# A change to a kernel

A Trainium2 kernel in Tile. Each change is traced through the code before it is run; then its result is given, and at the end why.

## The inputs

From the reference program:

~~~python
kernel_name = 'mk_conv_preact_d2_conv_nhwc32_825e79'
~~~

The reference program's inputs, by name, type and shape:

~~~text
x: float32 [16, 256, 32, 32]
L0_conv_pos_embedding: float32 [1, 1024, 256]
L0_conv_w_qkv: float32 [256, 384]
L0_conv_w_out: float32 [128, 256]
L0_conv_b_out: float32 [256]
L0_conv_w_ff1: float32 [256, 128]
L0_conv_b_ff1: float32 [128]
L0_conv_w_ff2: float32 [128, 256]
L0_conv_b_ff2: float32 [256]
L0_conv_g1: float32 [256]
L0_conv_beta1: float32 [256]
L0_conv_g2: float32 [256]
L0_conv_beta2: float32 [256]
L1_conv_rel_h: float32 [1, 256, 1, 32]
L1_conv_rel_w: float32 [1, 256, 32, 1]
L1_conv_gate_w: float32 [256, 256, 3]
L1_conv_gate_b: float32 [256]
L1_conv_in_proj_w: float32 [1024, 256]
L1_conv_conv_w: float32 [512, 1, 4]
L1_conv_conv_b: float32 [512]
L1_conv_x_proj_w: float32 [144, 512]
L1_conv_dt_proj_w: float32 [512, 16]
L1_conv_dt_proj_b: float32 [512]
L1_conv_A_log: float32 [512, 64]
L1_conv_D: float32 [512]
L1_conv_out_proj_w: float32 [256, 512]
~~~

## The kernel

This version passes the check below.

~~~python
from contextlib import ExitStack
from itertools import chain
import concourse.bass as bass
import concourse.tile as tile
from concourse import mybir
from concourse._compat import with_exitstack
from concourse.bass import ds, ts
from concourse.masks import make_identity
F32 = mybir.dt.float32
BF16 = mybir.dt.bfloat16
AF = mybir.ActivationFunctionType
ALU = mybir.AluOpType
AX = mybir.AxisListType
PSUM = bass.MemoryType.PSUM
DRAM = bass.MemoryType.DRAM
P = 128
C = 256
KC = C // P
L = 1024
HL = 512
NG = 16
HEADS, DH = 4, 32
INNER = HEADS * DH
NJ = L // P
DI = 512
ND = DI // P
NS = 64
RANK = 16
CONV = 4
TB = 256
NT = L // TB
SLOTS = 32
UNITS = ND * NT * 2 * 8
_COLS = {}
_n = 0
for _name, _w in (
    ("b_out", KC), ("b_ff2", KC), ("g1", KC), ("beta1", KC), ("g2", KC), ("beta2", KC),
    ("b_ff1", 1), ("conv_b", ND), ("dt_b", ND), ("D", ND),
    ("conv_w", ND * CONV), ("rel_h", KC * 32), ("rel_w", KC * 32), ("A_log", ND * NS),
):
    _COLS[_name] = (_n, _w)
    _n += _w
NV = _n
@with_exitstack
def attention_then_scan_kernel(
    ctx: ExitStack,
    tc: tile.TileContext,
    x: bass.AP,
    pos: bass.AP,
    w_qk: bass.AP,
    w_v: bass.AP,
    w_out: bass.AP,
    w_ff1: bass.AP,
    w_ff2: bass.AP,
    w_gate: bass.AP,
    w_in: bass.AP,
    w_x: bass.AP,
    w_dt: bass.AP,
    w_o: bass.AP,
    gate_bias: bass.AP,
    vecs: bass.AP,
    out: bass.AP,
):
    nc = tc.nc
    B = x.shape[0]
    def pool(name, bufs, **kw):
        return ctx.enter_context(tc.tile_pool(name=name, bufs=bufs, **kw))
    const = pool("const", 1)
    wts = pool("wts", 1)
    wide = pool("wide", 8)
    half = pool("half", 4)
    pcp = pool("pcp", 2)
    ptp = pool("ptp", 4)
    small = pool("small", 2)
    dutp = pool("dutp", 5)
    blk = pool("blk", 2)
    hst = pool("hst", 1)
    dram = pool("dram", 2, space=DRAM)
    dram1 = pool("dram1", 1, space=DRAM)
    aps = pool("aps", 4, space=PSUM)
    yps = pool("yps", 1, space=PSUM)
    accp = pool("accp", 1, space=PSUM)
    mm = pool("mm", 2, space=PSUM)
    def psum(name, dims=P):
        return mm.tile([P, HL], F32, name=name, tag="mm")[:dims]
    def work(name, n=L):
        return wide.tile([P, L + 2 + CONV], F32, name=name, tag="wide")[:, :n]
    def hwork(name):
        return half.tile([P, HL], F32, name=name, tag="half")
    def hs(h):
        return ts(h, HL)
    vec = const.tile([P, NV], F32, name="vec")
    nc.sync.dma_start(vec, vecs)
    def col(name, i=0, n=1):
        o, w = _COLS[name]
        assert i + n <= w
        return vec[:, o + i : o + i + n]
    gate_b = const.tile([P, HL], F32, name="gate_b")
    for q in range(2):
        nc.sync.dma_start(gate_b[:, ts(q, C)], gate_bias.partition_broadcast(P))
    ident = const.tile([P, P], F32, name="ident")
    make_identity(nc, ident)
    avg = const.tile([P, P], F32, name="avg")
    nc.vector.memset(avg, 1.0 / C)
    eps = const.tile([P, 1], F32, name="eps")
    nc.vector.memset(eps, 1e-5)
    cwh = const.tile([P, ND * CONV], F32, name="cwh")
    nc.vector.tensor_scalar(cwh, col("conv_w", 0, ND * CONV), 0.5, None, ALU.mult)
    cbh = const.tile([P, ND], F32, name="cbh")
    nc.vector.tensor_scalar(cbh, col("conv_b", 0, ND), 0.5, None, ALU.mult)
    a_neg = work("a_neg", ND * NS)
    nc.scalar.activation(a_neg, col("A_log", 0, ND * NS), AF.Exp)
    nc.vector.tensor_scalar(a_neg, a_neg, -1.0, None, ALU.mult)
    acol = const.tile([P, DI // 2], F32, name="acol")
    for k in range(ND):
        ps = psum("acol_ps")
        for j in range(2):
            nc.tensor.matmul(
                ps[ts(j, NS), :64], a_neg[:, ts(k, NS)], ident[:, j:P:2], start=True, stop=True
            )
        nc.scalar.copy(acol[:, ts(k, 64)], ps[:, :64])
    pick = const.tile([96, 16, 2, NS], BF16, name="pick")
    for p in range(3):
        r = ts(p, 32)
        v = ident[r, r].rearrange("p (i j) -> p i j", j=2)
        nc.vector.tensor_copy(pick[r], v.unsqueeze(3).to_broadcast([32, 16, 2, NS]))
    par = const.tile([P, 2], F32, name="par")
    turn = const.tile([P, 32], F32, name="turn")
    grid = ident.rearrange("p (g r) -> p g r", g=4)
    for j in range(2):
        nc.vector.tensor_reduce(par[:, j : j + 1], grid[:, :, j:16:2], AX.XY, ALU.add)
    nc.vector.tensor_tensor(
        turn.rearrange("p (g c) -> p g c", g=4), grid[:, :, 0:16:2], grid[:, :, 1:16:2], ALU.add
    )
    rel = dram1.tile([C, L], F32, name="rel", tag="rel")
    for k in range(KC):
        t = work("rel_s").rearrange("p (i j) -> p i j", j=32)
        rh = col("rel_h", 32 * k, 32).unsqueeze(1).to_broadcast([P, 32, 32])
        rw = col("rel_w", 32 * k, 32).unsqueeze(2).to_broadcast([P, 32, 32])
        nc.vector.tensor_copy(t, rh)
        nc.vector.tensor_tensor(t, t, rw, ALU.add)
        nc.sync.dma_start(rel[ts(k, P), :], t)
    def weights(*specs):
        w = wts.tile([P, 4672], F32, name="w", tag="w")
        at, views = 0, []
        for src, k in specs:
            n = src.shape[-1]
            if k == 0:
                v = w[: src.shape[0], at : at + n]
                nc.sync.dma_start(v, src)
                at += n
            else:
                v = w[:, at : at + k * n].rearrange("p (k e) -> p k e", k=k)
                nc.sync.dma_start(v, src.rearrange("(k p) e -> p k e", p=P))
                at += k * n
            views.append(v)
        return views
    def grouped(ap):
        return ap.rearrange("p (h g t) -> p h g t", g=NG, t=2)
    def over_group(s):
        return s.unsqueeze(1).unsqueeze(3).to_broadcast([P, L // (2 * NG), NG, 2])
    def group_norm(src, dst):
        def sum_of(part, s, k):
            view = part.rearrange("p (h g t) -> p g h t", g=NG, t=2)
            nc.vector.tensor_reduce(s[:, k, :], view, AX.XY, ALU.add)
        def mean_of(s, name):
            m = psum(f"{name}_ps")[:, :NG]
            for k in range(KC):
                nc.tensor.matmul(m, avg, s[:, k, :], start=(k == 0), stop=(k == KC - 1))
            return m
        per = C / (C * L / NG)
        s = small.tile([P, KC, NG], F32, name="gn_s", tag="gn_s")
        for k in range(KC):
            sum_of(src[k], s, k)
            yield
        m = mean_of(s, "gn_m")
        yield
        nc.vector.tensor_scalar(m, m, per, None, ALU.mult)
        s = small.tile([P, KC, NG], F32, name="gn_q", tag="gn_s")
        for k in range(KC):
            nc.vector.tensor_tensor(grouped(dst[k]), grouped(src[k]), over_group(m), ALU.subtract)
            yield
            q = work("gn_sq")
            nc.scalar.activation(q, dst[k], AF.Square)
            yield
            sum_of(q, s, k)
            yield
        v = mean_of(s, "gn_v")
        yield
        nc.scalar.activation(v, v, AF.Ln, bias=eps, scale=per)
        nc.scalar.activation(v, v, AF.Exp, scale=-0.5)
        yield
        for k in range(KC):
            nc.vector.tensor_tensor(grouped(dst[k]), grouped(dst[k]), over_group(v), ALU.mult)
            yield
    def layer_norm(src, dst, g, b):
        vs = []
        for h in range(2):
            m = psum("ln_m")
            for k in range(KC):
                nc.tensor.matmul(m, avg, src[k][:, hs(h)], start=(k == 0), stop=(k == KC - 1))
            yield
            qs = []
            for k in range(KC):
                d = dst[k][:, hs(h)]
                nc.vector.tensor_tensor(d, src[k][:, hs(h)], m, ALU.subtract)
            yield
            for k in range(KC):
                q = hwork("ln_sq")
                nc.scalar.activation(q, dst[k][:, hs(h)], AF.Square)
                qs.append(q)
            yield
            v = psum("ln_v")
            for k in range(KC):
                nc.tensor.matmul(v, avg, qs[k], start=(k == 0), stop=(k == KC - 1))
            vs.append(v)
            yield
        for v in vs:
            nc.scalar.activation(v, v, AF.Ln, bias=eps)
        for v in vs:
            nc.scalar.activation(v, v, AF.Exp, scale=-0.5)
        yield
        for h in range(2):
            for k in range(KC):
                d = dst[k][:, hs(h)]
                nc.vector.tensor_tensor(d, d, vs[h], ALU.mult)
            yield
        for h in range(2):
            for k in range(KC):
                d = dst[k][:, hs(h)]
                nc.scalar.activation(d, d, AF.Identity, bias=col(b, k), scale=col(g, k))
            yield
    state = [dict() for _ in range(B)]
    def load_x(b, src):
        xs = []
        for k in range(KC):
            t = work("xs")
            nc.sync.dma_start(t, src[ts(k, P), :])
            xs.append(t)
        return xs
    def store(dst, tiles):
        for k, t in enumerate(tiles):
            nc.sync.dma_start(dst[ts(k, P), :], t)
    def attention_layer(b):
        wqk_s, wv_s, wout_s, wff1_s, wff2_s = weights(
            (w_qk, KC), (w_v, KC), (w_out, 1), (w_ff1, KC), (w_ff2, 1)
        )
        xs = load_x(b, x[b])
        tok = load_x(b, pos)
        yield
        gn = [work("gn") for _ in range(KC)]
        yield from group_norm(xs, gn)
        for k in range(KC):
            nc.vector.tensor_tensor(tok[k], tok[k], gn[k], ALU.add)
            yield
        kept = dram.tile([C, L], F32, name="kept", tag="kept")
        store(kept, tok)
        xn = [work("xn") for _ in range(KC)]
        yield from layer_norm(tok, xn, "g1", "beta1")
        vv = []
        for g in range(2):
            t = work("vv").rearrange("p (j h e) -> p j h e", j=NJ // 2, h=HEADS)
            nc.vector.memset(t[:, :, :, DH:], 1.0)
            ps = psum("v_ps").rearrange("p (j e) -> p j e", j=NJ // 2)
            for j in range(NJ // 2):
                for k in range(KC):
                    nc.tensor.matmul(
                        ps[:, j, :], xn[k][:, ts(g * (NJ // 2) + j, P)], wv_s[:, k, :],
                        start=(k == 0), stop=(k == KC - 1),
                    )
            yield
            nc.scalar.copy(t[:, :, :, :DH], ps.rearrange("p j (h d) -> p j h d", h=HEADS))
            vv.append(t)
        def query_key(pair):
            qa, ka = work("qa"), work("ka")
            for e in range(2):
                nc.vector.memset(ka[2 * DH * e + DH : 2 * DH * e + DH + 1], 1.0)
            for hf in range(2):
                ps = psum("qk_ps")
                for k in range(KC):
                    nc.tensor.matmul(
                        ps, wqk_s[:, k, ts(pair, P)], xn[k][:, hs(hf)],
                        start=(k == 0), stop=(k == KC - 1),
                    )
                yield
                for e in range(2):
                    o = 2 * DH * e
                    nc.scalar.activation(
                        qa[o : o + DH, hs(hf)], ps[o : o + DH], AF.Copy, scale=DH**-0.5
                    )
                    nc.scalar.copy(ka[o : o + DH, hs(hf)], ps[o + DH : o + 2 * DH])
            yield
            return qa, ka
        ao = sums = None
        for pair in range(HEADS // 2):
            qa, ka = yield from query_key(pair)
            mx = small.tile([P, 2, NJ, 2], F32, name="mx", tag="mx")
            waiting = []
            def maxima():
                for s, e, c, hf in waiting:
                    nc.vector.tensor_reduce(mx[:, e, c, hf : hf + 1], s, AX.X, ALU.max)
                waiting.clear()
            for c in range(NJ):
                for hf in range(2):
                    maxima()
                    for e in range(2):
                        r = ds(2 * DH * e, DH)
                        s = psum("s_ps")
                        nc.tensor.matmul(s, qa[r, ts(c, P)], ka[r, hs(hf)], start=True, stop=True)
                        waiting.append((s, e, c, hf))
                    yield
            maxima()
            neg = small.tile([P, 2, NJ], F32, name="neg", tag="neg")
            nc.vector.tensor_reduce(neg, mx, AX.X, ALU.max, negate=True)
            yield
            for e in range(2):
                o = 2 * DH * e + DH
                rows = []
                for hf in range(2):
                    row = psum("row_ps", 1)
                    for c in range(NJ // 2):
                        i = hf * (NJ // 2) + c
                        nc.tensor.matmul(
                            row[:, ts(c, P)], neg[:, e, i : i + 1], ident, start=True, stop=True
                        )
                    rows.append(row)
                yield
                for hf in range(2):
                    nc.scalar.copy(qa[o : o + 1, hs(hf)], rows[hf])
                yield
            if pair == 0:
                ao, sums = work("ao"), work("sums")
            for hf in range(2):
                av = accp.tile([P, HL], F32, name="av", tag="av")
                pts = []
                def values(j):
                    for e in range(2):
                        nc.tensor.matmul(
                            av[ts(e, 2 * DH)],
                            vv[j // (NJ // 2)][:, j % (NJ // 2), 2 * pair + e, :], pts[e],
                            start=(j == 0), stop=(j == NJ - 1),
                        )
                    pts.clear()
                for j in range(NJ):
                    if pts:
                        values(j - 1)
                    for e in range(2):
                        r = ds(2 * DH * e, DH + 1)
                        s = psum("st_ps")
                        nc.tensor.matmul(s, ka[r, ts(j, P)], qa[r, hs(hf)], start=True, stop=True)
                        pt = ptp.tile([P, HL], F32, name="pt", tag="pt")
                        nc.scalar.activation(pt, s, AF.Exp)
                        pts.append(pt)
                    yield
                values(NJ - 1)
                yield
                for e in range(2):
                    h, o = 2 * pair + e, 2 * DH * e
                    nc.scalar.copy(ao[ts(h, DH), hs(hf)], av[o : o + DH])
                    nc.scalar.copy(sums[ts(h, DH), hs(hf)], av[o + DH : o + 2 * DH])
                yield
        tok = load_x(b, kept)
        for hf in range(2):
            nc.vector.reciprocal(sums[:, hs(hf)], sums[:, hs(hf)])
            yield
            nc.vector.tensor_tensor(ao[:, hs(hf)], ao[:, hs(hf)], sums[:, hs(hf)], ALU.mult)
            yield
        for hf in range(2):
            outs = []
            for k in range(KC):
                ps = psum("o_ps")
                nc.tensor.matmul(ps, wout_s[:, 0, ts(k, P)], ao[:, hs(hf)], start=True, stop=True)
                outs.append(ps)
            yield
            for k in range(KC):
                t = tok[k][:, hs(hf)]
                nc.vector.scalar_tensor_tensor(t, outs[k], col("b_out", k), t, ALU.add, ALU.add)
            yield
        xs = load_x(b, x[b])
        xn = [work("xn2") for _ in range(KC)]
        yield from layer_norm(tok, xn, "g2", "beta2")
        for k in range(KC):
            nc.vector.tensor_tensor(xs[k], xs[k], tok[k], ALU.add)
            yield
        hdn = work("hdn")
        f1 = []
        for hf in range(2):
            ps = psum("f1_ps")
            for k in range(KC):
                nc.tensor.matmul(
                    ps, wff1_s[:, k, :], xn[k][:, hs(hf)], start=(k == 0), stop=(k == KC - 1)
                )
            f1.append(ps)
            yield
        for hf in range(2):
            nc.scalar.activation(hdn[:, hs(hf)], f1[hf], AF.Gelu, bias=col("b_ff1"))
        yield
        for hf in range(2):
            outs = []
            for k in range(KC):
                ps = psum("f2_ps")
                nc.tensor.matmul(ps, wff2_s[:, 0, ts(k, P)], hdn[:, hs(hf)], start=True, stop=True)
                outs.append(ps)
            yield
            for k in range(KC):
                t = xs[k][:, hs(hf)]
                nc.vector.scalar_tensor_tensor(t, outs[k], col("b_ff2", k), t, ALU.add, ALU.add)
            yield
        state[b]["xs"] = xs
        xr = dram.tile([C, L], F32, name="xr", tag="xr")
        state[b]["xr"] = xr
        store(xr, xs)
    def scan_inputs(b):
        st = state[b]
        wx_s, win_s, wdt_s, wg_s = weights(
            (w_x, ND), (w_in, KC), (w_dt, 0), (w_gate.rearrange("c t o -> c (t o)"), KC)
        )
        wg_s = wg_s.rearrange("p k (t o) -> p k t o", t=3)
        xs = st.pop("xs")
        xp = [work("xp", L + 2) for _ in range(KC)]
        body = [t[:, 1 : L + 1] for t in xp]
        for t in xp:
            nc.vector.memset(t[:, 0:1], 0.0)
            nc.vector.memset(t[:, L + 1 : L + 2], 0.0)
        yield from group_norm(xs, body)
        del xs
        rels = load_x(b, rel)
        yield
        yield
        for k in range(KC):
            nc.vector.tensor_tensor(body[k], body[k], rels[k], ALU.add)
            yield
        del rels
        zs = dram.tile([DI, L], F32, name="zs", tag="zs")
        for d in range(ND):
            z = work("z")
            for hf in range(2):
                ps = psum("z_ps")
                for k in range(KC):
                    nc.tensor.matmul(
                        ps, win_s[:, k, ds(DI + d * P, P)], body[k][:, hs(hf)],
                        start=(k == 0), stop=(k == KC - 1),
                    )
                yield
                t = hwork("z_t")
                nc.scalar.activation(t, ps, AF.Tanh, scale=0.5)
                yield
                nc.vector.scalar_tensor_tensor(z[:, hs(hf)], t, 1.0, ps, ALU.add, ALU.mult)
            nc.sync.dma_start(zs[ts(d, P), :], z)
        gs = dram.tile([C, L], F32, name="gs", tag="gs")
        for o in range(KC):
            g = work("g")
            for hf in range(2):
                ps = psum("g_ps")
                for q in range(2):
                    first = o * HL + hf * 2 + q
                    for i in range(3 * KC):
                        k, t = divmod(i, 3)
                        nc.tensor.matmul(
                            ps[:, ts(q, C)], xp[k][:, ds(first + t, P, 4)], wg_s[:, k, t, :],
                            start=(i == 0), stop=(i == 3 * KC - 1),
                        )
                    yield
                nc.vector.tensor_tensor(ps, ps, gate_b, ALU.add)
                yield
                nc.scalar.activation(g[:, hs(hf)], ps, AF.Tanh, scale=0.5)
            nc.sync.dma_start(gs[ts(o, P), :], g)
        us = []
        ud = dram.tile([DI, L], F32, name="ud", tag="ud")
        for d in range(ND):
            up = work("up", L + CONV - 1)
            nc.vector.memset(up[:, : CONV - 1], 0.0)
            u = work("u")
            last = d * CONV + CONV - 1
            for hf in range(2):
                ps = psum("u_ps")
                for k in range(KC):
                    nc.tensor.matmul(
                        ps, win_s[:, k, ts(d, P)], body[k][:, hs(hf)],
                        start=(k == 0), stop=(k == KC - 1),
                    )
                yield
                nc.scalar.copy(up[:, ds(CONV - 1 + hf * HL, HL)], ps)
                nc.scalar.activation(
                    u[:, hs(hf)], ps, AF.Identity,
                    bias=cbh[:, d : d + 1], scale=cwh[:, last : last + 1],
                )
                yield
            for t in range(CONV - 1):
                i = d * CONV + t
                nc.vector.scalar_tensor_tensor(
                    u, up[:, t : t + L], cwh[:, i : i + 1], u, ALU.mult, ALU.add
                )
                yield
            nc.scalar.activation(up[:, :L], u, AF.Tanh)
            yield
            nc.vector.scalar_tensor_tensor(u, up[:, :L], 1.0, u, ALU.add, ALU.mult)
            us.append(u)
            yield
            nc.sync.dma_start(ud[ts(d, P), :], u)
        del xp, body
        dt, bc = work("dt"), work("bc")
        for hf in range(2):
            for dst, lo, n in ((dt, 0, RANK), (bc, RANK, 2 * NS)):
                ps = psum("x_ps", n)
                for d in range(ND):
                    nc.tensor.matmul(
                        ps, wx_s[:, d, lo : lo + n], us[d][:, hs(hf)],
                        start=(d == 0), stop=(d == ND - 1),
                    )
                yield
                nc.scalar.copy(dst[:n, hs(hf)], ps)
        rows = dram.tile([2 * NS, L], F32, name="rows", tag="rows")
        yield
        nc.sync.dma_start(rows, bc)
        dps = dram.tile([ND * 3 * P, L], BF16, name="dps", tag="dps")
        dus = dram.tile([ND * NT * P, TB], F32, name="dus", tag="dus")
        dpv = dps.rearrange("(k p q) t -> k q p t", p=3, q=P)
        duv = dus.rearrange("(k t h m r) c -> k h r m t c", k=ND, t=NT, h=2, r=4)
        for d in range(ND):
            delta = work("delta")
            pss = []
            for hf in range(2):
                ps = psum("d_ps")
                nc.tensor.matmul(ps, wdt_s[:, ts(d, P)], dt[:RANK, hs(hf)], start=True, stop=True)
                pss.append(ps)
            yield
            es = [hwork("sp_e") for _ in range(2)]
            for e, ps in zip(es, pss):
                nc.scalar.activation(e, ps, AF.Abs, bias=col("dt_b", d))
                nc.scalar.activation(e, e, AF.Exp, scale=-1.0)
                nc.scalar.activation(ps, ps, AF.Relu, bias=col("dt_b", d))
            yield
            ss = [hwork("sp_s") for _ in range(2)]
            for s, e in zip(ss, es):
                nc.vector.tensor_scalar(s, e, 1.0, None, ALU.add)
                nc.vector.scalar_tensor_tensor(e, s, 1.0, e, ALU.subtract, ALU.subtract)
            yield
            for s in ss:
                nc.scalar.activation(s, s, AF.Ln)
            yield
            for hf in range(2):
                nc.vector.tensor_tensor(ss[hf], ss[hf], es[hf], ALU.subtract)
                nc.vector.tensor_tensor(delta[:, hs(hf)], ss[hf], pss[hf], ALU.add)
                yield
            del es, ss, pss
            du = work("du")
            nc.vector.tensor_tensor(du, delta, us[d], ALU.mult)
            yield
            for hh in range(2):
                for r in range(4):
                    at = 64 * hh + 16 * r
                    nc.sync.dma_start(
                        duv[d, hh, r], du[at : at + 16].rearrange("m (t c) -> m t c", t=NT)
                    )
            for hf in range(2):
                pc = pcp.tile([P, 3, HL], BF16, name="pc", tag="pc")
                o = delta[:, hs(hf)]
                nc.scalar.copy(pc[:, 0, :], o)
                yield
                nc.vector.tensor_tensor(o, o, pc[:, 0, :], ALU.subtract)
                yield
                nc.scalar.copy(pc[:, 1, :], o)
                yield
                nc.vector.tensor_tensor(pc[:, 2, :], o, pc[:, 1, :], ALU.subtract)
                yield
                nc.sync.dma_start(dpv[d][:, :, hs(hf)], pc)
        st.update(zs=zs, gs=gs, ud=ud, rows=rows, dps=dps, dus=dus)
        st["ys"] = dram.tile([DI, L], F32, name="ys", tag="ys")
        yield
    def gate_and_store(b):
        st = state[b]
        (wo_s,) = weights((w_o, ND))
        ys = []
        for d in range(ND):
            t = work("y")
            nc.sync.dma_start(t, st["ys"][ts(d, P), :])
            ys.append(t)
        gs, xs = load_x(b, st["gs"]), load_x(b, st["xr"])
        yield
        yield
        for o in range(KC):
            for hf in range(2):
                ps = psum("m_ps")
                for q in range(2):
                    first = o * HL + hf * 2 + q
                    for d in range(ND):
                        nc.tensor.matmul(
                            ps[:, ts(q, C)], ys[d][:, ds(first, P, 4)], wo_s[:, d, :],
                            start=(d == 0), stop=(d == ND - 1),
                        )
                    yield
                g = gs[o][:, hs(hf)]
                nc.vector.scalar_tensor_tensor(g, g, 1.0, ps, ALU.add, ALU.mult)
                t = xs[o][:, hs(hf)]
                nc.vector.scalar_tensor_tensor(t, g, 0.25, t, ALU.mult, ALU.add)
                yield
            nc.sync.dma_start(out[b, ts(o, P), :], xs[o])
        st.clear()
    units = [
        (b, k, t, h, i)
        for b in range(B) for k in range(ND) for t in range(NT) for h in range(2) for i in range(8)
    ]
    blocks, loaded, decays = {}, {}, {}
    now = {}
    def load(n):
        b, k, t, h, i = units[n]
        st = state[b]
        if (h, i) == (0, 0):
            pieces = blk.tile([96, ND, TB], BF16, name="pieces", tag="pieces")
            for p in range(3):
                nc.sync.dma_start(
                    pieces[ts(p, 32)],
                    st["dps"][ds((3 * k + p) * P, P), ts(t, TB)].rearrange("(r q) t -> q r t", q=32),
                )
            bt = blk.tile([P, TB], F32, name="bt", tag="bt")
            ct = blk.tile([P, TB], F32, name="ct", tag="ct")
            for j in range(2):
                nc.sync.dma_start(bt[ts(j, NS)], st["rows"][:NS, ts(t, TB)])
                nc.sync.dma_start(ct[ts(j, NS)], st["rows"][NS:, ts(t, TB)])
            blocks[b, k, t] = {"pieces": pieces, "bt": bt, "ct": ct}
        if (h, i) == (1, 4):
            u = blk.tile([P, TB], F32, name="u_y", tag="u_y")
            z = blk.tile([P, TB], F32, name="z_y", tag="z_y")
            nc.sync.dma_start(u, st["ud"][ts(k, P), ts(t, TB)])
            nc.sync.dma_start(z, st["zs"][ts(k, P), ts(t, TB)])
            blocks[b, k, t].update(u=u, z=z)
        du = dutp.tile([P, 4, TB], F32, name="dub", tag="dub")
        src = st["dus"].rearrange(
            "(k t h i j r) c -> k t h i j (r c)", k=ND, t=NT, h=2, i=8, j=2
        )[k, t, h, i]
        for j in range(2):
            nc.sync.dma_start(
                du[ts(j, NS)].rearrange("p r c -> p (r c)"), src[j : j + 1].partition_broadcast(NS)
            )
        loaded[n] = du
    def inputs(n):
        b, k, t, h, i = units[n]
        bt = blocks[b, k, t]["bt"].unsqueeze(1).to_broadcast([P, 2, TB])
        for r in range(2):
            v = loaded[n][:, ts(r, 2), :]
            nc.gpsimd.tensor_tensor(v, v, bt, ALU.mult)
    def decay(n):
        b, k, t, h, i = units[n]
        pieces = blocks[b, k, t]["pieces"]
        decays[n] = []
        for r in range(2):
            a = aps.tile([P, 2, TB], F32, name="a", tag="a")
            for e in range(2):
                w = pick[:, 8 * e + i].rearrange("p j n -> p (j n)")
                nc.tensor.matmul(a[:, e, :], w, pieces[:, 2 * h + r, :], start=True, stop=True)
            decays[n].append(a)
        for r in range(2):
            for e in range(2):
                q = 64 * k + 32 * h + 16 * r + 8 * e + i
                a = decays[n][r][:, e, :]
                nc.scalar.activation(a, a, AF.Exp, scale=acol[:, q : q + 1])
    def scan(n):
        b, k, t, h, i = units[n]
        if (t, i) == (0, 0):
            now["h", h] = hst.tile([P, SLOTS, TB], F32, name=f"h{h}", tag=f"h{h}")
        hbuf = now["h", h]
        for r in range(2):
            for e in range(2):
                s = 16 * r + 8 * e + i
                hh = hbuf[:, s, :]
                first = hbuf[:, s, TB - 1 : TB] if t else 0.0
                nc.vector.tensor_tensor_scan(
                    hh, decays[n][r][:, e, :], loaded[n][:, 2 * r + e, :], first, ALU.mult, ALU.add
                )
        del decays[n], loaded[n]
    def spread_c(b, k, t):
        if (k, t) == (0, 0):
            now["cd"] = hst.tile([P, TB // 8, P], F32, name="cd", tag="cd")
            nc.gpsimd.memset(now["cd"], 0.0)
        cd = now["cd"]
        ct = blocks[b, k, t]["ct"].rearrange("p (a c) -> p a c", c=8)
        for j in range(2):
            nc.scalar.copy(cd[ts(j, NS), :, j : j + 127 : 18], ct[ts(j, NS)])
    def outputs(b, k, t, h):
        if (t, h) == (0, 0):
            now["yb"] = yps.tile([P, HL], F32, name="yb", tag="yb")
            nc.vector.memset(now["yb"][:, :TB], 0.0)
        cd, yb, hbuf = now["cd"], now["yb"], now["h", h]
        def sums(s):
            for c in range(8):
                for g in range(4):
                    at = 32 * s + 8 * g + c
                    nc.tensor.matmul(
                        yb[32 * g : 32 * g + 16, ts(s, SLOTS)],
                        cd[:, at // 8, ts(at % 8, 16)], hbuf[:, :, at],
                        start=(c == 0), stop=(c == 7),
                    )
        for s in range(5):
            sums(s)
            yield
        sums(5)
        sums(6)
        yield
        sums(7)
        y2 = blk.tile([P, 2 * TB], F32, name="y2", tag="y2")
        for j in range(2):
            nc.scalar.activation(
                y2[:, j : 2 * TB : 2], yb[:, :TB], AF.Identity, scale=par[:, j : j + 1]
            )
        yield
        own = ts(h, 64)
        for s in range(8):
            nc.tensor.matmul(
                yb[own, ds(TB + 32 * s, 32)], y2[:, ts(s, 64)], turn, start=True, stop=True
            )
        yield
        u, z = blocks[b, k, t]["u"], blocks[b, k, t]["z"]
        nc.vector.scalar_tensor_tensor(
            u[own], u[own], col("D", k)[own], yb[own, TB:], ALU.mult, ALU.add
        )
        if h == 1:
            nc.vector.tensor_tensor(u, u, z, ALU.mult)
            nc.sync.dma_start(state[b]["ys"][ts(k, P), ts(t, TB)], u)
            del blocks[b, k, t]
    def prepare(b):
        return chain(attention_layer(b), scan_inputs(b))
    steps = sum(1 for _ in prepare(0))
    AHEAD = 4
    for n in range(AHEAD):
        load(n)
    for n in range(2):
        inputs(n)
        decay(n)
    running = []
    side, left = iter(()), 0.0
    for n, (b, k, t, h, i) in enumerate(units):
        at = n % UNITS
        if at == 0:
            parts, total = [], 0
            if b > 0:
                parts.append(gate_and_store(b - 1))
                total += 15
            if b + 1 < B:
                parts.append(prepare(b + 1))
                total += steps
            side = chain(*parts)
            rate, due = total / (UNITS - 22), 0.0
        if at == UNITS - AHEAD:
            for _ in side:
                pass
        if n + AHEAD < len(units):
            load(n + AHEAD)
        if n + 2 < len(units):
            inputs(n + 2)
        for g in list(running):
            if next(g, g) is g:
                running.remove(g)
        if i == 0 and n > 0:
            g = outputs(*units[n - 1][:4])
            next(g)
            running.append(g)
        if (h, i) == (0, 7):
            spread_c(b, k, t)
        if at >= 12:
            due += rate
            while due >= 1.0:
                next(side, None)
                due -= 1.0
        scan(n)
        if n + 2 < len(units):
            decay(n + 2)
    for g in running:
        for _ in g:
            pass
    for _ in outputs(*units[-1][:4]):
        pass
    for _ in gate_and_store(B - 1):
        pass
def kernel(**inputs):
    import numpy as np
    import concourse.bacc as bacc
    from concourse.bass_utils import run_bass_kernel_spmd
    a0 = {k[8:]: np.asarray(v) for k, v in inputs.items() if k.startswith("L0_conv_")}
    a1 = {k[8:]: np.asarray(v) for k, v in inputs.items() if k.startswith("L1_conv_")}
    x = np.asarray(inputs["x"])
    B = x.shape[0]
    def by_part(v, k):
        return v.reshape(k, P, -1).transpose(1, 0, 2).reshape(P, -1)
    qkv = a0["w_qkv"].reshape(C, 3, HEADS, DH)
    parts = {
        "b_out": by_part(a0["b_out"], KC), "b_ff2": by_part(a0["b_ff2"], KC),
        "g1": by_part(a0["g1"], KC), "beta1": by_part(a0["beta1"], KC),
        "g2": by_part(a0["g2"], KC), "beta2": by_part(a0["beta2"], KC),
        "b_ff1": by_part(a0["b_ff1"], 1),
        "conv_b": by_part(a1["conv_b"], ND), "dt_b": by_part(a1["dt_proj_b"], ND),
        "D": by_part(a1["D"], ND), "conv_w": by_part(a1["conv_w"], ND),
        "rel_h": by_part(a1["rel_h"], KC), "rel_w": by_part(a1["rel_w"], KC),
        "A_log": by_part(a1["A_log"], ND),
    }
    arrays = {
        "x": x.reshape(B, C, L),
        "pos": a0["pos_embedding"][0].T,
        "w_qk": qkv[:, :2].transpose(0, 2, 1, 3).reshape(C, 2 * INNER),
        "w_v": qkv[:, 2].reshape(C, INNER),
        "w_out": a0["w_out"],
        "w_ff1": a0["w_ff1"],
        "w_ff2": a0["w_ff2"],
        "w_gate": a1["gate_w"].transpose(1, 2, 0),
        "w_in": a1["in_proj_w"].T,
        "w_x": a1["x_proj_w"].T,
        "w_dt": a1["dt_proj_w"].T,
        "w_o": a1["out_proj_w"].T,
        "gate_bias": a1["gate_b"][None],
        "vecs": np.concatenate([parts[n] for n in _COLS], axis=1),
    }
    arrays = {f"in_{k}_dram": np.ascontiguousarray(v) for k, v in arrays.items()}
    nc = bacc.Bacc("TRN2", target_bir_lowering=False, num_devices=1)
    args = [
        nc.dram_tensor(k, v.shape, mybir.dt.from_np(v.dtype), kind="ExternalInput").ap()
        for k, v in arrays.items()
    ]
    args.append(nc.dram_tensor("out_0_dram", (B, C, L), F32, kind="ExternalOutput").ap())
    with tile.TileContext(nc) as tc:
        attention_then_scan_kernel(tc, *args)
    r = run_bass_kernel_spmd(nc, [arrays], core_ids=[0])
    return r.results[0]["out_0_dram"].reshape(x.shape)
~~~

## The check

Each version is built for the chip and then run in the instruction-level simulator with its race detector on. The run must end, and the outputs must be finite and agree with the reference within bounds. A version can fail by a data race, a semaphore race, a deadlock, NaN or inf, wrong values, a read of memory that it has not written, or a refusal by the build. The simulator fills memory that was never written with NaN and refuses most reads of bytes that still belong to an earlier tile. Tile gives a tile its slot at its first write; tiles of one tag take their slots in the order in which the code first writes them, while other ready work may be reordered; a deadlock over slots is found when the kernel is built.

## Change 1, to the kernel above

~~~diff
--- before.py
+++ after.py
@@ -69,7 +69,7 @@
     wts = pool("wts", 1)
     wide = pool("wide", 8)
     half = pool("half", 4)
-    pcp = pool("pcp", 2)
+    pcp = pool("pcp", 1)
     ptp = pool("ptp", 4)
     small = pool("small", 2)
     dutp = pool("dutp", 5)
@@ -116,22 +116,22 @@
         ps = psum("acol_ps")
         for j in range(2):
             nc.tensor.matmul(
-                ps[ts(j, NS), :64], a_neg[:, ts(k, NS)], ident[:, j:P:2], start=True, stop=True
+                ps[ts(j, NS), :64].rearrange("p (h s) -> p h s", h=2), a_neg[:, ts(k, NS)],
+                ident.rearrange("p (h j s) -> p h j s", h=2, j=2)[:, :, j], start=True, stop=True,
             )
         nc.scalar.copy(acol[:, ts(k, 64)], ps[:, :64])
     pick = const.tile([96, 16, 2, NS], BF16, name="pick")
     for p in range(3):
         r = ts(p, 32)
-        v = ident[r, r].rearrange("p (i j) -> p i j", j=2)
+        v = ident[r, r].rearrange("p (j i) -> p i j", j=2)
         nc.vector.tensor_copy(pick[r], v.unsqueeze(3).to_broadcast([32, 16, 2, NS]))
-    par = const.tile([P, 2], F32, name="par")
-    turn = const.tile([P, 32], F32, name="turn")
+    turn = const.tile([P, 4, 32], F32, name="turn")
+    nc.vector.memset(turn, 0.0)
     grid = ident.rearrange("p (g r) -> p g r", g=4)
-    for j in range(2):
-        nc.vector.tensor_reduce(par[:, j : j + 1], grid[:, :, j:16:2], AX.XY, ALU.add)
-    nc.vector.tensor_tensor(
-        turn.rearrange("p (g c) -> p g c", g=4), grid[:, :, 0:16:2], grid[:, :, 1:16:2], ALU.add
-    )
+    for e in range(2):
+        for j in range(2):
+            v = turn[:, 2 * e + j].rearrange("p (g c e) -> p g c e", g=4, e=2)[:, :, :, e]
+            nc.vector.tensor_copy(v, grid[:, :, 2 * e + j : 16 : 4])
     rel = dram1.tile([C, L], F32, name="rel", tag="rel")
     for k in range(KC):
         t = work("rel_s").rearrange("p (i j) -> p i j", j=32)
@@ -515,8 +515,8 @@
         nc.sync.dma_start(rows, bc)
         dps = dram.tile([ND * 3 * P, L], BF16, name="dps", tag="dps")
         dus = dram.tile([ND * NT * P, TB], F32, name="dus", tag="dus")
-        dpv = dps.rearrange("(k p q) t -> k q p t", p=3, q=P)
-        duv = dus.rearrange("(k t h m r) c -> k h r m t c", k=ND, t=NT, h=2, r=4)
+        dpv = dps.rearrange("(k p j s h q) t -> k h j q s p t", k=ND, p=3, j=2, h=2, q=2)
+        duv = dus.rearrange("(k t d) c -> k d t c", k=ND, t=NT)
         for d in range(ND):
             delta = work("delta")
             pss = []
@@ -547,24 +547,21 @@
             du = work("du")
             nc.vector.tensor_tensor(du, delta, us[d], ALU.mult)
             yield
-            for hh in range(2):
-                for r in range(4):
-                    at = 64 * hh + 16 * r
-                    nc.sync.dma_start(
-                        duv[d, hh, r], du[at : at + 16].rearrange("m (t c) -> m t c", t=NT)
-                    )
+            nc.sync.dma_start(duv[d], du.rearrange("d (t c) -> d t c", t=NT))
+            pc = pcp.tile([P, 3, L], BF16, name="pc", tag="pc")
             for hf in range(2):
-                pc = pcp.tile([P, 3, HL], BF16, name="pc", tag="pc")
                 o = delta[:, hs(hf)]
-                nc.scalar.copy(pc[:, 0, :], o)
-                yield
-                nc.vector.tensor_tensor(o, o, pc[:, 0, :], ALU.subtract)
-                yield
-                nc.scalar.copy(pc[:, 1, :], o)
-                yield
-                nc.vector.tensor_tensor(pc[:, 2, :], o, pc[:, 1, :], ALU.subtract)
-                yield
-                nc.sync.dma_start(dpv[d][:, :, hs(hf)], pc)
+                nc.scalar.copy(pc[:, 0, hs(hf)], o)
+                yield
+                nc.vector.tensor_tensor(o, o, pc[:, 0, hs(hf)], ALU.subtract)
+                yield
+                nc.scalar.copy(pc[:, 1, hs(hf)], o)
+                yield
+                nc.vector.tensor_tensor(pc[:, 2, hs(hf)], o, pc[:, 1, hs(hf)], ALU.subtract)
+                yield
+            for i in range(8):
+                h, j, q = i // 4, i // 2 % 2, i % 2
+                nc.sync.dma_start(dpv[d, h, j, q], pc[ts(i, 16)])
         st.update(zs=zs, gs=gs, ud=ud, rows=rows, dps=dps, dus=dus)
         st["ys"] = dram.tile([DI, L], F32, name="ys", tag="ys")
         yield
@@ -608,11 +605,10 @@
         st = state[b]
         if (h, i) == (0, 0):
             pieces = blk.tile([96, ND, TB], BF16, name="pieces", tag="pieces")
-            for p in range(3):
-                nc.sync.dma_start(
-                    pieces[ts(p, 32)],
-                    st["dps"][ds((3 * k + p) * P, P), ts(t, TB)].rearrange("(r q) t -> q r t", q=32),
-                )
+            nc.sync.dma_start(
+                pieces,
+                st["dps"][ts(k, 3 * P), ts(t, TB)].rearrange("(p q) t -> p q t", q=4),
+            )
             bt = blk.tile([P, TB], F32, name="bt", tag="bt")
             ct = blk.tile([P, TB], F32, name="ct", tag="ct")
             for j in range(2):
@@ -626,13 +622,13 @@
             nc.sync.dma_start(z, st["zs"][ts(k, P), ts(t, TB)])
             blocks[b, k, t].update(u=u, z=z)
         du = dutp.tile([P, 4, TB], F32, name="dub", tag="dub")
-        src = st["dus"].rearrange(
-            "(k t h i j r) c -> k t h i j (r c)", k=ND, t=NT, h=2, i=8, j=2
-        )[k, t, h, i]
-        for j in range(2):
-            nc.sync.dma_start(
-                du[ts(j, NS)].rearrange("p r c -> p (r c)"), src[j : j + 1].partition_broadcast(NS)
-            )
+        src = st["dus"][ts(k * NT + t, P)].rearrange(
+            "(h j i r) c -> h i j (r c)", h=2, j=2, i=8
+        )[h, i]
+        nc.sync.dma_start(
+            du.rearrange("p r c -> p (r c)"),
+            src.unsqueeze(1).to_broadcast([2, NS, 4 * TB]),
+        )
         loaded[n] = du
     def inputs(n):
         b, k, t, h, i = units[n]
@@ -647,12 +643,12 @@
         for r in range(2):
             a = aps.tile([P, 2, TB], F32, name="a", tag="a")
             for e in range(2):
-                w = pick[:, 8 * e + i].rearrange("p j n -> p (j n)")
-                nc.tensor.matmul(a[:, e, :], w, pieces[:, 2 * h + r, :], start=True, stop=True)
+                w = pick[:, i % 4 * 4 + 2 * r + e].rearrange("p j n -> p (j n)")
+                nc.tensor.matmul(a[:, e, :], w, pieces[:, 2 * h + i // 4, :], start=True, stop=True)
             decays[n].append(a)
         for r in range(2):
             for e in range(2):
-                q = 64 * k + 32 * h + 16 * r + 8 * e + i
+                q = 64 * k + 32 * h + 4 * i + 2 * r + e
                 a = decays[n][r][:, e, :]
                 nc.scalar.activation(a, a, AF.Exp, scale=acol[:, q : q + 1])
     def scan(n):
@@ -662,7 +658,7 @@
         hbuf = now["h", h]
         for r in range(2):
             for e in range(2):
-                s = 16 * r + 8 * e + i
+                s = 4 * i + 2 * r + e
                 hh = hbuf[:, s, :]
                 first = hbuf[:, s, TB - 1 : TB] if t else 0.0
                 nc.vector.tensor_tensor_scan(
@@ -671,48 +667,49 @@
         del decays[n], loaded[n]
     def spread_c(b, k, t):
         if (k, t) == (0, 0):
-            now["cd"] = hst.tile([P, TB // 8, P], F32, name="cd", tag="cd")
+            now["cd"] = hst.tile([P, TB // 8, 80], F32, name="cd", tag="cd")
             nc.gpsimd.memset(now["cd"], 0.0)
-        cd = now["cd"]
-        ct = blocks[b, k, t]["ct"].rearrange("p (a c) -> p a c", c=8)
         for j in range(2):
-            nc.scalar.copy(cd[ts(j, NS), :, j : j + 127 : 18], ct[ts(j, NS)])
+            to = now["cd"][ts(j, NS)].rearrange("p a (c x) -> p a c x", x=20)
+            nc.scalar.copy(
+                to[:, :, :, j:4:2],
+                blocks[b, k, t]["ct"][ts(j, NS)].rearrange("p (a c e) -> p a c e", c=4, e=2),
+            )
     def outputs(b, k, t, h):
         if (t, h) == (0, 0):
             now["yb"] = yps.tile([P, HL], F32, name="yb", tag="yb")
-            nc.vector.memset(now["yb"][:, :TB], 0.0)
+            nc.vector.memset(now["yb"], 0.0)
         cd, yb, hbuf = now["cd"], now["yb"], now["h", h]
         def sums(s):
-            for c in range(8):
+            for c in range(4):
                 for g in range(4):
-                    at = 32 * s + 8 * g + c
+                    at = 32 * s + 8 * g + 2 * c
                     nc.tensor.matmul(
-                        yb[32 * g : 32 * g + 16, ts(s, SLOTS)],
-                        cd[:, at // 8, ts(at % 8, 16)], hbuf[:, :, at],
-                        start=(c == 0), stop=(c == 7),
+                        yb[32 * g : 32 * g + 16, ts(s, 2 * SLOTS)],
+                        cd[:, at // 8, ts(c, 16)], hbuf[:, :, at : at + 2],
+                        start=(c == 0), stop=(c == 3),
                     )
-        for s in range(5):
+        for s in range(0, 8, 2):
             sums(s)
-            yield
-        sums(5)
-        sums(6)
-        yield
-        sums(7)
+            sums(s + 1)
+            if s < 6:
+                yield
         y2 = blk.tile([P, 2 * TB], F32, name="y2", tag="y2")
-        for j in range(2):
-            nc.scalar.activation(
-                y2[:, j : 2 * TB : 2], yb[:, :TB], AF.Identity, scale=par[:, j : j + 1]
-            )
+        nc.scalar.copy(y2, yb)
+        yield
+        for s in range(8):
+            for e in range(2):
+                for j in range(2):
+                    nc.tensor.matmul(
+                        yb[64 * h + 32 * j : 64 * h + 32 * j + 32, ts(s, 32)],
+                        y2[:, 64 * s + e : 64 * s + 64 : 2], turn[:, 2 * e + j],
+                        start=(e == 0), stop=(e == 1),
+                    )
         yield
         own = ts(h, 64)
-        for s in range(8):
-            nc.tensor.matmul(
-                yb[own, ds(TB + 32 * s, 32)], y2[:, ts(s, 64)], turn, start=True, stop=True
-            )
-        yield
         u, z = blocks[b, k, t]["u"], blocks[b, k, t]["z"]
         nc.vector.scalar_tensor_tensor(
-            u[own], u[own], col("D", k)[own], yb[own, TB:], ALU.mult, ALU.add
+            u[own], u[own], col("D", k)[own], yb[own, :TB], ALU.mult, ALU.add
         )
         if h == 1:
             nc.vector.tensor_tensor(u, u, z, ALU.mult)
@@ -755,7 +752,7 @@
             g = outputs(*units[n - 1][:4])
             next(g)
             running.append(g)
-        if (h, i) == (0, 7):
+        if (h, i) == (0, 5):
             spread_c(b, k, t)
         if at >= 12:
             due += rate
@@ -772,6 +769,17 @@
         pass
     for _ in gate_and_store(B - 1):
         pass
+    last = {}
+    order = mybir.DependencyInfo(mybir.DependencyClass.NoSync, mybir.DependencyReason.DATA)
+    queues = (
+        mybir.EngineType.PE, mybir.EngineType.Activation,
+        mybir.EngineType.DVE, mybir.EngineType.Pool,
+    )
+    for ins in list(nc.cur_bb.bb.instructions):
+        if ins.engine in queues:
+            if ins.engine in last:
+                tc.add_manual_dep(ins, last[ins.engine], order, reason="program order")
+            last[ins.engine] = ins.name
 def kernel(**inputs):
     import numpy as np
     import concourse.bacc as bacc
~~~

### Trace

1. The diff in order.
- `pcp` goes from 2 buffers to 1, while `pc` grows from HL to L columns.
- `acol` and `pick` use a new channel split.
- `par` is removed; `turn` becomes [P,4,32].
- `dps` and `dus` get new row orders, in the writes (`dpv`, `duv`) and the loads (`pieces`, `dub`).
- `decay` and `scan` use new indices for `pick`, `acol` and the slot.
- `cd` shrinks to [P,32,80], with a new `spread_c` pattern.
- `outputs` uses 64-column groups, a full-bank `memset`, a plain copy and an accumulating `turn` matmul that lands in `yb[:, :TB]`.
- `spread_c` moves from (0,7) to (0,5).
- A loop at the end adds manual edges on PE, ACT, DVE and Pool.

2. Do the du channels line up with the slots? `duv[d]` writes row (k,t,d) with d natural. The load splits `(h j i r)` with r=4, so the channel is 64h+32j+4i+r4. `scan` takes `loaded[n][:, 2 * r + e, :]` into `s = 4 * i + 2 * r + e`. Unit h=1, i=3, r=1, e=0 gives s=14, so channel 64+32j+14. Slot s therefore means channel 64h+32j+s.

3. Do the delta pieces give that same channel? Writer i=5 has h=1, j=0, q=1 and source partitions 80..95, which are 64h+32j+16q. Its rows are p·128+j·64+s·4+h·2+q. The loader reads row 4·P96+q4, so P96=32p+16j+s and q4=2h+q. `pick` with "(j i)" is 1 where P96%32 = 16j+i'. `decay` uses i' = i%4·4+2r+e and block 2h+i//4, so the channel is 64h+32j+16(i//4)+4(i%4)+2r+e = 64h+32j+s. Shapes agree: [16,3,1024] on both sides of the write, [96,4,256] on both sides of the load.

4. `acol`: `ident` columns (h j s) at fixed j give column 32h+s for channel 64h+32j+s. `q = 64 * k + 32 * h + 4 * i + 2 * r + e` selects exactly that column. The output is viewed as [64,2,32] and the moving operand is [128,2,32].

5. `cd`: column 20c+j+2e holds C at time 8a+2c+e, on half j. The window `ts(c, 16)` starts at 16c, so the row is 4c+2e+j. The nonzero columns 0-3, 20-23, 40-43 and 60-63 each fall in their own window only. c=3, e=1, j=1 gives row 15, the last. Columns 64..79 are never read, and the Pool memset zeroes everything else.

6. `sums`: yb[32g+4c+2e+j, 64s+2·slot+tt] holds C(time 32s+8g+2c+e)·h(time 32s+8g+2c+tt), useful where tt=e. The `turn` step reads `y2[:, 64 * s + e : 64 * s + 64 : 2]`, that is tt=e, 32 slots. `turn[:, 2e+j]` has a 1 from partition 32g+4c+2e+j to column 8g+2c+e. The result is partition 64h+32j+slot, column 32s+8g+2c+e, which is the natural channel and time. Even columns come from e=0, odd from e=1, and the unused mixtures meet zero.

7. Can one group clear another's bits? Per the Trainium skill's PSUM page, a starting matmul clears bits of the bank over the quadrants it writes, not the data. In `sums`, the four g are four quadrants and the c loop finishes before the next s starts. In `turn`, j=0 and j=1 are different quadrants, and s closes at e=1 before s+1 begins. No open group loses its partial sum.

8. Are rows 16-31 of each quadrant finite? The full memset of `yb` gives zeros. After h=0 the turn results occupy rows 0..63, columns 0..255, finite. `y2` copies them, and `turn` has zero rows there. The `nc.vector.memset(turn, 0.0)` precedes the copies, so 0 times finite remains 0.

9. Is overwriting `yb[:, :TB]` safe? The matmuls write what ACT has just read into `y2`, and DVE reads it before the next sums. All are tracked accesses to one tile, so Tile waits. The bank is not touched by two engines unordered.

10. Is `spread_c` at (0,5) early? The previous h=1 generator starts at i=0 with s=0,1; i=1, i=2 and i=3 do the rest of the sums, and i=3 also writes `y2`. i=4 does the turn and i=5 the final. The last read of `cd` is i=3, in code before (0,5). The new C is read first at (1,0). At a new b the single `cd` slot is freed by those same i=3 reads, so its memset can start.

11. Do the manual edges make a slot deadlock? They put each compute engine in program order, so it is enough that each tag fits its buffers in code order.
- `wide`: pair 1 holds xn 2, vv 2, ao, sums, qa, ka = 8. Gate holds 4+2+2 = 8. The convolution at d=3 holds xp 2, u 4, up 1 = 7. The delta loop holds us 4, dt, delta, du = 7, and the next delta follows the last read of the old one.
- `mm`: layer norm holds v0 and m1, then v0 and v1, since the subtract precedes v1. Scores consume two before making two. Delta holds its two until both additions.
- `half`: es and ss make 4.
- `aps`: after scan(n), n+1 and n+2 make 4.
- `dutp`: n..n+4 make 5.
- `pcp`: 1, the next copy waiting for eight DMAs on the unpinned SP queue.
- `hst`: h0 of the next k starts after the earlier outputs in code.
Every tag fits, so sequential execution is a valid order.

12. Which way does an edge point? The call gives `ins` and the earlier instruction's name. Read as "ins after last", it matches data flow. The printed lines do not show the builder's body; the reason string and argument order agree with that reading.

13. Operands. `hbuf[:, :, at : at + 2]` is [128,32,2] against a 64-column output: equal counts, slot outer, tt inner. The `dub` source [2,64,1024] against [128,1024] also has equal counts, with a repeated source only, which the DMA page permits. Whether the builder wants equal ranks is not printed. The fp32 output starts at 0/32/64/96. `spread_c` has three free dimensions on both sides.

14. Space: `pc` 6144 bytes as before, `turn` and `par` grow by a few hundred bytes, `cd` falls from 16384 to 10240. PSUM stays at 4+1+1+2 = 8 banks.

15. Weighing. The channel maps agree end to end, the accumulation groups are isolated per quadrant, and the tags fit in program order. The riskiest new access is the turn matmul into `yb[:, :TB]`, closed by `nc.scalar.copy(y2, yb)` before it and the full memset. The residual doubts are the edge direction and the unequal operand ranks. A pass is forecast.

Verdict before the run: it passes the check (chance of passing: 77 in 100).

### Result

The version passed the check. It also gave the right result on a Trainium2 chip.

## Why change 1 passed

A near version deadlocked:

~~~text
DeadlockException: Deadlock detected!
Tile turn_ps_10885 (needed by I-10886, InstMatmult from kernel.py::704) is waiting for a slot of tag 'mm' of pool 'mm' (bufs=2); all of that tag's slots are held by d_ps_10803, d_ps_10805.
Tile dub_10965 (needed by I-10966, InstDMACopy from kernel.py::628) is waiting for a slot of tag 'dub' (without tag= or offset=, a tile's tag is its name) of pool 'dutp' (bufs=5); all of that tag's slots are held by dub_10707, dub_10758, dub_10821, dub_10881, dub_10940.
[cut]
~~~

From that version to this one:

~~~diff
--- before.py
+++ after.py
@@ -627,5 +627,5 @@
         )[h, i]
         nc.sync.dma_start(
-            du.rearrange("(j n) r c -> j n (r c)", j=2),
+            du.rearrange("p r c -> p (r c)"),
             src.unsqueeze(1).to_broadcast([2, NS, 4 * TB]),
         )
@@ -698,10 +698,9 @@
         nc.scalar.copy(y2, yb)
         yield
-        ps = psum("turn_ps")
         for s in range(8):
             for e in range(2):
                 for j in range(2):
                     nc.tensor.matmul(
-                        ps[64 * h + 32 * j : 64 * h + 32 * j + 32, ts(s, 32)],
+                        yb[64 * h + 32 * j : 64 * h + 32 * j + 32, ts(s, 32)],
                         y2[:, 64 * s + e : 64 * s + 64 : 2], turn[:, 2 * e + j],
                         start=(e == 0), stop=(e == 1),
@@ -711,5 +710,5 @@
         u, z = blocks[b, k, t]["u"], blocks[b, k, t]["z"]
         nc.vector.scalar_tensor_tensor(
-            u[own], u[own], col("D", k)[own], ps[own, :TB], ALU.mult, ALU.add
+            u[own], u[own], col("D", k)[own], yb[own, :TB], ALU.mult, ALU.add
         )
         if h == 1:
~~~

The easiest place to break is the transposing `turn` matmul, because the closing loop pins PE, ACT, DVE and Pool to program order, so a tag that does not fit its `bufs` in that order can deadlock. The passing line writes `yb[64 * h + 32 * j : ...]`, a bank `outputs` already owns, and takes no slot of `mm`.

The near version wrote `psum("turn_ps")`. Its message says `turn_ps_10885` waits for a slot of `mm` (bufs=2) held by `d_ps_10803` and `d_ps_10805`. The softplus code in `scan_inputs` keeps its two `d_ps` tiles across several `yield`s, until the additions of `pss[hf]`. The main loop advances `outputs` between those yields, so a third `mm` tile can fall while both are held.

The cut message does not print the rest of the cycle. Likely: the pinned PE stops at the turn matmul; later decays and the `u[own]` operation starve; the pinned DVE cannot reach the additions that free `d_ps`. The waiting `dub_10965`, with all five slots held, fits scans that no longer run.

Reusing `yb` is safe: `nc.scalar.copy(y2, yb)` is read out first, Tile orders the accesses, and each `turn` group closes (e=0, e=1) before the next starts in its quadrants. The slot rule comes from the message; the zero-region rule from the Trainium skill's PSUM page.

The trace in hindsight. Step 11 decided it: it counted the tags of seven pools in program order (it left out `const`, `wts`, `ptp`, `small`, `blk`, `yps`, `accp` and the DRAM pools, so its "Every tag fits" went further than its count), and its `mm` line, "Delta holds its two until both additions", is exactly the holding pair in the near version's message. Step 9 covers the reused bank. One detail is false: step 14 says that `turn` and `par` grow, but the diff removes `par`, as step 1 says, and only `turn` grows, from 128 to 512 bytes per partition; the conclusion on space stands. Step 12 rested on a guess at the edge direction, and step 13 left open the unequal ranks of the `dub` load; the build and passing run settle both for this version. Step 11 did not say that `outputs` interleaves with the side generator at its yields, the reason an added `mm` tile is fatal; here `outputs` takes none.

To carry over. When compute engines are pinned to program order and generators interleave, count a tag's live tiles across all the generators that share it: two `d_ps` held over yields leave no `mm` slot for a third tile in `outputs`.
